# Regrouping of the semaphore declarations in a fused three-stage decoder kernel, with small clean-ups of unused names

A Trainium2 kernel in raw Bass, reviewed for correctness before it was run.

## The reference

~~~python
import numpy as np
import jax
import jax.numpy as jnp
def _softmax(x, axis=-1):
    return jax.nn.softmax(x, axis=axis)
def _gelu(x):
    return jax.nn.gelu(x, approximate=True)
def _silu(x):
    return jax.nn.silu(x)
def _sigmoid(x):
    return jax.nn.sigmoid(x)
def _layernorm(x, axis=-1, eps=1e-05):
    m = jnp.mean(x, axis=axis, keepdims=True)
    v = jnp.var(x, axis=axis, keepdims=True)
    return (x - m) / jnp.sqrt(v + eps)
def _scatter_add(tgt, idx, src, axis=0):
    return tgt.at[idx].add(src)
def _segment_sum(src, seg, n):
    return jax.ops.segment_sum(src, seg, n)
kernel_name = 'mk_decoder_postln_d1_seqx_r4_b71158'
def setup_inputs(seed: int=0):
    np.random.seed(seed)
    _w = jnp.asarray
    def _rec_inputs():
        import jax
        import jax.numpy as jnp
        _rk = jax.random.key(seed)
        x = 7.22e-05 + 1 * jax.random.normal(jax.random.fold_in(_rk, 1), (16, 256, 512), jnp.float32)
        _lenS = 256 - jax.random.randint(jax.random.fold_in(_rk, 7), (16,), 0, max(1, 256 // 4) + 1, jnp.int32)
        _lenS2 = 256 - jax.random.randint(jax.random.fold_in(_rk, 8), (16,), 0, max(1, 256 // 4) + 1, jnp.int32)
        _ctx_2048P = jax.random.normal(jax.random.fold_in(_rk, 11), (16, 16, 512), jnp.float32)
        _ctx_2048c = jax.random.dirichlet(jax.random.fold_in(_rk, 511), 0.3 * jnp.ones((16,), jnp.float32), (16, 256))
        _ctx_2048t = jnp.einsum('bsk,bkd->bsd', _ctx_2048c, _ctx_2048P)
        _ctx_2048t = _ctx_2048t * jax.lax.rsqrt(jnp.mean(jnp.square(_ctx_2048t)) + 1e-12) * 0.953939
        ctx_2048 = 4.13588e-05 + 0.999923 * (_ctx_2048t + 0.3 * jax.random.normal(jax.random.fold_in(_rk, 611), (16, 256, 512), jnp.float32))
        return (x, ctx_2048)
    x, ctx_2048 = _rec_inputs()
    def _L0_attn_setup():
        import jax, jax.numpy as jnp
        import numpy as np
        BATCH, SEQ, D_MODEL, N_HEADS, D_HEAD = (2, 512, 512, 16, 128)
        ATTN_SCALE = np.sqrt(D_HEAD).astype(np.float32)
        IGNORE = jnp.float32(-100000.0)
        key = jax.random.key(seed)
        ks = jax.random.split(key, 5)
        init = 1.0 / np.sqrt(D_MODEL)
        return {'x': jax.random.normal(ks[0], (BATCH, SEQ, D_MODEL), jnp.float32), 'W_Q': jax.random.normal(ks[1], (N_HEADS, D_MODEL, D_HEAD), jnp.float32) * init, 'W_K': jax.random.normal(ks[2], (N_HEADS, D_MODEL, D_HEAD), jnp.float32) * init, 'W_V': jax.random.normal(ks[3], (N_HEADS, D_MODEL, D_HEAD), jnp.float32) * init, 'W_O': jax.random.normal(ks[4], (N_HEADS, D_HEAD, D_MODEL), jnp.float32) * init, 'b_Q': jnp.zeros((N_HEADS, D_HEAD), jnp.float32), 'b_K': jnp.zeros((N_HEADS, D_HEAD), jnp.float32), 'b_V': jnp.zeros((N_HEADS, D_HEAD), jnp.float32), 'b_O': jnp.zeros((D_MODEL,), jnp.float32)}
    _L0_attn_all = _L0_attn_setup()
    _L0_attn_in = {k: v for k, v in _L0_attn_all.items() if k in ('W_Q', 'W_K', 'W_V', 'W_O', 'b_Q', 'b_K', 'b_V', 'b_O')}
    del _L0_attn_all
    def _L0_xattn_setup():
        import jax, jax.numpy as jnp
        import numpy as np
        B, S, DIM, HD = (4, 256, 512, 128)
        H = DIM // HD
        GN_EPS = 0.001
        def _decay_masks(n_heads, seq_len):
            gam = 1.0 - 2.0 ** (-5.0 - jnp.arange(n_heads, dtype=jnp.float32))
            idx = jnp.arange(seq_len, dtype=jnp.float32)
            expo = idx[None, :] - idx[:, None]
            D = jnp.where(expo[None, :, :] <= 0, gam[:, None, None] ** expo[None, :, :], 0.0)
            return D / jnp.sqrt(D.sum(axis=-1))[:, None, :]
        key = jax.random.key(seed)
        ks = jax.random.split(key, 8)
        x = jax.random.normal(ks[0], (B, S, DIM), dtype=jnp.float32)
        k = jax.random.normal(ks[1], (B, S, DIM), dtype=jnp.float32)
        v = jax.random.normal(ks[2], (B, S, DIM), dtype=jnp.float32)
        Wh = jax.random.normal(ks[3], (H, HD, HD), dtype=jnp.float32) / np.sqrt(HD)
        wg_w = jax.random.normal(ks[4], (DIM, DIM), dtype=jnp.float32) / np.sqrt(DIM)
        wo_w = jax.random.normal(ks[5], (DIM, DIM), dtype=jnp.float32) / np.sqrt(DIM)
        gn_gamma = jnp.ones((DIM,), dtype=jnp.float32)
        gn_beta = jnp.zeros((DIM,), dtype=jnp.float32)
        return {'x': x, 'k': k, 'v': v, 'Wh': Wh, 'wg_w': wg_w, 'wo_w': wo_w, 'gn_gamma': gn_gamma, 'gn_beta': gn_beta}
    _L0_xattn_all = _L0_xattn_setup()
    _L0_xattn_in = {k: v for k, v in _L0_xattn_all.items() if k in ('Wh', 'wg_w', 'wo_w', 'gn_gamma', 'gn_beta')}
    del _L0_xattn_all
    def _L0_ffn_setup():
        import jax, jax.numpy as jnp
        import numpy as np
        EPS = 1e-08
        def _quantize(w):
            gamma = jnp.mean(jnp.abs(w))
            return jnp.clip(jnp.round(w / (gamma + EPS)), -1.0, 1.0)
        def _bitlinear(x, w):
            return jnp.matmul(x, _quantize(w).T)
        key = jax.random.key(seed)
        k1, k2, k3, k4 = jax.random.split(key, 4)
        d, h = (512, 1408)
        x = jax.random.normal(k1, (4, 512, d), dtype=jnp.float32)
        w1 = jax.random.normal(k2, (h, d), dtype=jnp.float32)
        w2 = jax.random.normal(k3, (h, d), dtype=jnp.float32)
        w3 = jax.random.normal(k4, (d, h), dtype=jnp.float32)
        return {'x': x, 'w1': w1, 'w2': w2, 'w3': w3}
    _L0_ffn_all = _L0_ffn_setup()
    _L0_ffn_in = {k: v for k, v in _L0_ffn_all.items() if k in ('w1', 'w2', 'w3')}
    del _L0_ffn_all
    return {'x': x, 'ctx_2048': ctx_2048, 'L0_attn_W_Q': _L0_attn_in['W_Q'], 'L0_attn_W_K': _L0_attn_in['W_K'], 'L0_attn_W_V': _L0_attn_in['W_V'], 'L0_attn_W_O': _L0_attn_in['W_O'], 'L0_attn_b_Q': _L0_attn_in['b_Q'], 'L0_attn_b_K': _L0_attn_in['b_K'], 'L0_attn_b_V': _L0_attn_in['b_V'], 'L0_attn_b_O': _L0_attn_in['b_O'], 'L0_xattn_Wh': _L0_xattn_in['Wh'], 'L0_xattn_wg_w': _L0_xattn_in['wg_w'], 'L0_xattn_wo_w': _L0_xattn_in['wo_w'], 'L0_xattn_gn_gamma': _L0_xattn_in['gn_gamma'], 'L0_xattn_gn_beta': _L0_xattn_in['gn_beta'], 'L0_ffn_w1': _L0_ffn_in['w1'], 'L0_ffn_w2': _L0_ffn_in['w2'], 'L0_ffn_w3': _L0_ffn_in['w3']}
def reference(x, ctx_2048, L0_attn_W_Q, L0_attn_W_K, L0_attn_W_V, L0_attn_W_O, L0_attn_b_Q, L0_attn_b_K, L0_attn_b_V, L0_attn_b_O, L0_xattn_Wh, L0_xattn_wg_w, L0_xattn_wo_w, L0_xattn_gn_gamma, L0_xattn_gn_beta, L0_ffn_w1, L0_ffn_w2, L0_ffn_w3):
    import jax
    import jax.numpy as jnp
    def _L0_attn_ref(x, W_Q, W_K, W_V, W_O, b_Q, b_K, b_V, b_O):
        import jax, jax.numpy as jnp
        import numpy as np
        BATCH, SEQ, D_MODEL, N_HEADS, D_HEAD = (2, 512, 512, 16, 128)
        ATTN_SCALE = np.sqrt(D_HEAD).astype(np.float32)
        IGNORE = jnp.float32(-100000.0)
        q = jnp.einsum('bpd,hde->bphe', x, W_Q) + b_Q
        k = jnp.einsum('bpd,hde->bphe', x, W_K) + b_K
        v = jnp.einsum('bpd,hde->bphe', x, W_V) + b_V
        scores = jnp.einsum('bqhe,bkhe->bhqk', q, k) / ATTN_SCALE
        S = x.shape[1]
        causal = jnp.tril(jnp.ones((S, S), bool))
        scores = jnp.where(causal, scores, IGNORE)
        attn = jax.nn.softmax(scores, axis=-1)
        z = jnp.einsum('bkhe,bhqk->bqhe', v, attn)
        out = jnp.einsum('bqhe,hed->bqd', z, W_O) + b_O
        return out
    def _L0_xattn_ref(x, k, v, Wh, wg_w, wo_w, gn_gamma, gn_beta):
        import jax, jax.numpy as jnp
        import numpy as np
        B, S, DIM, HD = (4, 256, 512, 128)
        H = DIM // HD
        GN_EPS = 0.001
        def _decay_masks(n_heads, seq_len):
            gam = 1.0 - 2.0 ** (-5.0 - jnp.arange(n_heads, dtype=jnp.float32))
            idx = jnp.arange(seq_len, dtype=jnp.float32)
            expo = idx[None, :] - idx[:, None]
            D = jnp.where(expo[None, :, :] <= 0, gam[:, None, None] ** expo[None, :, :], 0.0)
            return D / jnp.sqrt(D.sum(axis=-1))[:, None, :]
        b, s, dim = x.shape
        h, hd, _ = Wh.shape
        xh = x.reshape(b, s, h, hd)
        kh = k.reshape(b, s, h, hd)
        vh = v.reshape(b, s, h, hd)
        Q = jnp.einsum('bshd,hde->bshe', xh, Wh)
        K = jnp.einsum('bshd,hde->bshe', kh, Wh)
        V = jnp.einsum('bshd,hde->bshe', vh, Wh)
        scores = jnp.einsum('bshe,bthe->bhst', Q, K) / jnp.sqrt(jnp.float32(hd))
        Dn = _decay_masks(h, s)
        masked = scores * Dn[None, :, :, :]
        A = jnp.maximum(jnp.abs(masked.sum(axis=0)), 1.0)
        O = jnp.einsum('hst,bthe->bshe', A, V).reshape(b, s, dim)
        mu = O.mean(axis=-1, keepdims=True)
        var = O.var(axis=-1, keepdims=True)
        Y = (O - mu) / jnp.sqrt(var + GN_EPS) * gn_gamma + gn_beta
        W = jax.nn.relu(x @ wg_w)
        return W * Y @ wo_w
    def _L0_ffn_ref(x, w1, w2, w3):
        import jax, jax.numpy as jnp
        import numpy as np
        EPS = 1e-08
        def _quantize(w):
            gamma = jnp.mean(jnp.abs(w))
            return jnp.clip(jnp.round(w / (gamma + EPS)), -1.0, 1.0)
        def _bitlinear(x, w):
            return jnp.matmul(x, _quantize(w).T)
        x1 = _bitlinear(x, w1)
        x2 = _bitlinear(x, w2)
        hidden = jax.nn.sigmoid(x1) * x2
        return _bitlinear(hidden, w3)
    x = _layernorm(x + _L0_attn_ref(x, L0_attn_W_Q, L0_attn_W_K, L0_attn_W_V, L0_attn_W_O, L0_attn_b_Q, L0_attn_b_K, L0_attn_b_V, L0_attn_b_O), axis=-1)
    x = _layernorm(x + _L0_xattn_ref(x, ctx_2048, ctx_2048, L0_xattn_Wh, L0_xattn_wg_w, L0_xattn_wo_w, L0_xattn_gn_gamma, L0_xattn_gn_beta), axis=-1)
    x = _layernorm(x + _L0_ffn_ref(x, L0_ffn_w1, L0_ffn_w2, L0_ffn_w3), axis=-1)
    return x
_drawn_inputs = setup_inputs
def setup_inputs(seed=0):
    import zlib
    import numpy as np
    out = dict(_drawn_inputs(seed))
    spreads = {'L0_attn_b_Q': (0.0, 0.1),
     'L0_attn_b_K': (0.0, 0.1),
     'L0_attn_b_V': (0.0, 0.1),
     'L0_attn_b_O': (0.0, 0.1),
     'L0_xattn_gn_gamma': (1.0, 0.2),
     'L0_xattn_gn_beta': (0.0, 0.1)}
    factors = {}
    for name, (base, spread) in spreads.items():
        noise = np.random.default_rng([zlib.crc32(name.encode()), seed]).standard_normal(out[name].shape)
        drawn = base * np.exp(spread * noise) if base else spread * noise
        out[name] = jnp.asarray(drawn.astype(out[name].dtype))
    for name, factor in factors.items():
        out[name] = (out[name] * factor).astype(out[name].dtype)
    return out
~~~

## The kernel before

This version passed the check below.

Parts that the change does not touch are left out, as marked.

~~~python
from contextlib import ExitStack
import concourse.bass as bass
from concourse import mybir
F32 = mybir.dt.float32
F32R = mybir.dt.float32r
ACT = mybir.ActivationFunctionType
ALU = mybir.AluOpType
AX_X = mybir.AxisListType.X
P = 128
BATCH, SEQ, DIM = 16, 256, 512
HEADS, DH = 16, 128
CH = DIM // P
TPB = SEQ // P
TILES = BATCH * TPB
GROUPS, GH = 4, 4
STEPS = BATCH * GH
UNITS = 16
RING = 4
KEYS = P + SEQ
MASKED = -1e30
LN_EPS = 1e-5
GN_EPS = 1e-3
XH = DIM // DH
PAIRS = BATCH // 2
FF = 1408
FC = FF // P
ABS_COLS = DIM * FF // P // (GROUPS * BATCH)
HALVES = (range(0, 2), range(2, 4))
SPLIT_LAST = ((0, 1, 2), (3, 4, 5), (6, 7), (8, 9))
SPLIT_FIRST = ((10, 11), (), (12, 13, 14, 15), ())
SPLIT_BEFORE = range(0, 10)
def after(events):
    return events + 1
class Batch:
    def __init__(self, c, it=0, hg=0):
        self.c, self.it, self.hg = c, it, hg
        self.slot = c % 2
        self.half = it + c // 2
        self.index = 2 * it + c
        at = c if isinstance(it, int) else None
        self.first, self.second, self.last = (at == 0), (at == 1), (at == BATCH - 1)
        self.all = BATCH * hg + self.index
        self.start = isinstance(self.all, int) and self.all < 2
        self.end = self.last and isinstance(hg, int) and hg == GROUPS - 1
    def next(self):
        return Batch(0, 0, self.hg + 1) if self.last else Batch(self.c + 1, self.it, self.hg)
    def prev(self):
        return Batch(BATCH - 1, 0, self.hg - 1) if self.first else Batch(self.c - 1, self.it, self.hg)
def over_batches(eng, body):
    body(Batch(0))
    with eng.Fori(0, (BATCH - 2) // 2) as it:
        body(Batch(1, it))
        body(Batch(2, it))
    body(Batch(BATCH - 1))
def over_batches_1(eng, body):
    body(Batch(0))
    with eng.Fori(0, (BATCH - 4) // 2) as it:
        body(Batch(1, it))
        body(Batch(2, it))
    for b in range(BATCH - 3, BATCH):
        body(Batch(b))
def over_groups(eng, body):
    def inner(hg):
        with eng.Fori(0, (BATCH - 2) // 2) as it:
            body(Batch(1, it, hg))
            body(Batch(2, it, hg))
        body(Batch(BATCH - 1, 0, hg))
    body(Batch(0))
    with eng.Fori(0, GROUPS - 1) as hg:
        inner(hg)
        body(Batch(0, 0, hg + 1))
    inner(GROUPS - 1)
def pick(tensor, n, count=1):
    if isinstance(n, int):
        return tensor[:, n, :] if count == 1 else tensor[:, n:n + count, :]
    found = tensor[:, bass.ds(n, count), :]
    return found.rearrange("p o n -> p (o n)") if count == 1 else found
def decoder_kernel(nc, t, out):
    with ExitStack() as ctx:
        def sb(name, shape, dt=F32, scope=ctx):
            return scope.enter_context(nc.sbuf_tensor(name, shape, dt))
        def sem(name):
            return ctx.enter_context(nc.semaphore(name))
        psum = ctx.enter_context(nc.psum_tensor("psum", [P, 8, 512], F32))
        bank = [psum[:, i, :] for i in range(8)]
        ps_q, ps_k, ps_v, ps_o, ps_s, ps_pt, ps_z = bank[:7]
# ... lines 87 to 135 left out
        wtot = sb("wtot", [P, 3], F32, cross_1)
        zeros = sb("zeros", [P, P], F32, cross_1)
        xq_hi = sb("xq_hi", [P, 2, XH, SEQ], F32R, cross_1)
        xq_lo = sb("xq_lo", [P, 2, XH, SEQ], F32R, cross_1)
        wx_raw = sb("wx_raw", [P, 2, XH * DH], F32, cross_1)
        decay = sb("decay", [P, XH, KEYS], F32, cross_1)
        a_raw = sb("a_raw", [P, XH, KEYS], F32, cross_1)
        g_hi = sb("g_hi", [P, XH, DH], F32R, cross_1)
        g_lo = sb("g_lo", [P, XH, DH], F32R, cross_1)
        cross_1.close()
        cross_2 = ExitStack()
        xv_hi = sb("xv_hi", [P, TPB, XH, 2, DH], F32R, cross_2)
        xv_lo = sb("xv_lo", [P, TPB, XH, 2, DH], F32R, cross_2)
        gate = sb("gate", [P, 4, DIM], F32, cross_2)
        y_raw = sb("y_raw", [P, 2, DIM], F32, cross_2)
        wyt_hi = sb("wyt_hi", [P, 2, CH, P], F32R, cross_2)
        wyt_lo = sb("wyt_lo", [P, 2, CH, P], F32R, cross_2)
        gamma = sb("gamma", [P, DIM], F32, cross_2)
        beta = sb("beta", [P, DIM], F32, cross_2)
        wgo_hi = sb("wgo_hi", [P, 2, CH, DIM], F32R, cross_2)
        unsplit = ExitStack()
        wgo_raw = sb("wgo_raw", [P, 2, CH, DIM], F32, unsplit)
        unsplit.close()
        wgo_lo = sb("wgo_lo", [P, 2, CH, DIM], F32R, cross_2)
        cross_2.close()
        cross.close()
        ffn = ExitStack()
        f_raw = sb("f_raw", [P, RING, 512], F32, ffn)
        xn2 = sb("xn2", [P, 2, TPB, DIM], F32, ffn)
        f_neg = sb("f_neg", [P, 2, 512], F32, ffn)
        sig = sb("sig", [P, 2, 512], F32, ffn)
        xt2_hi = sb("xt2_hi", [P, 2, CH, SEQ], F32R, ffn)
        xt2_lo = sb("xt2_lo", [P, 2, CH, SEQ], F32R, ffn)
        f_w = sb("f_w", [P, 3 * FC, 512], F32R, ffn)
        hid = sb("hid", [P, 2, 512], F32, ffn)
        hid_hi = sb("hid_hi", [P, 2, 512], F32R, ffn)
        hid_lo = sb("hid_lo", [P, 2, 512], F32R, ffn)
        y3 = sb("y3", [P, 4, DIM], F32, ffn)
        ffn.close()
        def bias_of(b, kind, h):
            column = (b.hg * 3 + kind) * GH + h
            return bias_all[:, column:column + 1] if isinstance(column, int) else bias_all[:, bass.ds(column, 1)]
        UNIT_V, UNIT_QK, UNIT_O = 0, 4, 12
        def unit_qk(kind, h):
            return UNIT_QK + 2 * h + kind
        s_const = sem("s_const")
        s_primed = sem("s_primed")
        s_wdma = [sem(f"s_wdma{i}") for i in range(RING)]
        s_xdma = [sem(f"s_xdma{i}") for i in range(2)]
        s_accin = [sem(f"s_accin{i}") for i in range(2)]
        progress = (s_bias, s_whi, s_wlo, s_x, s_q, s_k, s_v, s_o, s_scores, s_pt, s_z,
         s_qhi, s_khi, s_vhi, s_exp, s_pthi, s_zhi,
         s_max, s_qlo, s_klo, s_vlo, s_inv, s_norm, s_ptlo, s_zlo, s_acc, s_xhi) = tuple(
            sem(n) for n in
            "s_bias s_whi s_wlo s_x s_q s_k s_v s_o s_scores s_pt s_z "
            "s_qhi s_khi s_vhi s_exp s_pthi s_zhi "
            "s_max s_qlo s_klo s_vlo s_inv s_norm s_ptlo s_zlo s_acc s_xhi".split())
        s_out = sem("s_out")
        s_ctxdma = [sem(f"s_ctxdma{i}") for i in range(2)]
        s_const2, s_gdma = (sem(n) for n in "s_const2 s_gdma".split())
        s_wgo = [sem(f"s_wgo{i}") for i in range(2)]
        s_absdma = [sem(f"s_absdma{i}") for i in range(2)]
        s_fdma = [sem(f"s_fdma{i}") for i in range(RING)]
        names = ("s_bo s_bn s_aggr s_var s_rdev s_mean s_xn s_xt s_xthi s_xtlo s_ctxhi s_ctxlo s_xq s_xqhi s_xqlo s_xs "
                 "s_g s_ghi s_glo s_whsplit s_wh s_araw s_ahi s_alo s_back s_xv s_xvhi s_xvlo s_xo s_gate s_relu "
                 "s_yc s_ys s_wy s_wyt s_wythi s_wytlo s_xout s_res s_gohi s_golo s_abs s_ones "
                 "s_tot s_totps s_thr s_neg s_fw s_up s_sig s_hid s_hhi s_hlo s_down s_y3 s_y3n s_yout").split()
        (s_bo, s_bn, s_aggr, s_var, s_rdev, s_mean, s_xn, s_xt, s_xthi, s_xtlo, s_ctxhi, s_ctxlo, s_xq, s_xqhi, s_xqlo, s_xs,
         s_g, s_ghi, s_glo, s_whsplit, s_wh, s_araw, s_ahi, s_alo, s_back, s_xv, s_xvhi, s_xvlo, s_xo, s_gate,
         s_relu, s_yc, s_ys, s_wy, s_wyt, s_wythi, s_wytlo, s_xout, s_res, s_gohi, s_golo, s_abs, s_ones,
         s_tot, s_totps, s_thr, s_neg, s_fw, s_up, s_sig, s_hid, s_hhi, s_hlo, s_down, s_y3, s_y3n,
         s_yout) = later = tuple(sem(n) for n in names)
        block = ctx.enter_context(nc.Block())
        @block.sync
        def _(sp):
            def load_w(hg, u):
                if not (isinstance(hg, int) and hg * UNITS + u < RING):
                    sp.wait_ge(s_wlo, after(hg * UNITS + u - RING + 1))
                sp.dma_start(w_raw[:, u % RING, :], pick(t["w_attn"].rearrange("u p n -> p u n"), hg * UNITS + u)
                             ).then_inc(s_wdma[u % RING], 16)
            def load_abs(b):
                if not b.start:
                    sp.wait_ge(s_abs, after(b.all - 1))
                sp.dma_start(w_abs[:, b.slot, :], pick(t["w_abs"].rearrange("b p n -> p b n"), b.all)
                             ).then_inc(s_absdma[b.slot], 16)
            def load_residual(b):
                if not b.start:
                    sp.wait_ge(s_accin[b.slot], 16 * b.half)
                sp.dma_start(pick(acc, TPB * b.index, TPB), pick(t["x"], TPB * b.index, TPB)
                             ).then_inc(s_accin[b.slot], 16)
            def load_x(b, residual):
                if not b.start:
                    sp.wait_ge(s_x, after(b.all - 1))
                sp.dma_start(x_raw[:, b.slot, :], pick(t["xT"].rearrange("b p n -> p b n"), b.index)
                             ).then_inc(s_xdma[b.slot], 16)
                if residual:
                    load_residual(b)
            def inner_x(hg, residual):
                with sp.Fori(0, (BATCH - 2) // 2) as it:
                    for c in (2, 3):
                        load_x(Batch(c, it, hg), residual)
                        load_abs(Batch(c, it, hg))
            def ahead(hg):
                for u in range(RING):
                    load_w(hg + 1, u)
                load_x(Batch(0, 0, hg + 1), False)
                load_abs(Batch(0, 0, hg + 1))
                load_x(Batch(1, 0, hg + 1), False)
                for u in range(RING, UNITS):
                    load_w(hg + 1, u)
                load_abs(Batch(1, 0, hg + 1))
            load_x(Batch(0), False)
            for u in range(2):
                load_w(0, u)
            for dst, src in ((bias_all, "biases"), (ident, "identity"), (mask, "causal"), (bo_rows, "b_o")):
                sp.dma_start(dst[:, :], t[src]).then_inc(s_const, 16)
                if src == "biases":
                    load_w(0, 2)
                    load_w(0, 3)
            load_residual(Batch(0))
            sp.wait_ge(s_primed, 2)
            for u in range(RING, UNITS):
                load_w(0, u)
# ... lines 259 to 267 left out
            inner_x(GROUPS - 1, False)
            sp.wait_ge(s_k, after(GROUPS * STEPS))
            for dst, src in ((wx_raw, "w_head"), (decay, "decay")):
                sp.dma_start(dst[:, :, :], t[src]).then_inc(s_const2, 16)
            def load_ctx(n, b):
                if not isinstance(n, int) or n >= 2:
                    sp.wait_ge(s_ctxlo, after(n - 1))
                sp.dma_start(ctx_raw[:, b.slot, :], pick(t["ctxT"].rearrange("b p n -> p b n"), b.index)
                             ).then_inc(s_ctxdma[b.slot], 16)
            def pass_1(b):
                load_ctx(b.index, b)
                if b.first:
                    sp.wait_ge(s_acc, after(GROUPS * TILES))
                    sp.dma_start(wgo_raw[:, 0, :, :], t["w_gate"]).then_inc(s_wgo[0], 16)
                elif b.last:
# ... lines 283 to 285 left out
            load_ctx(BATCH + 1, Batch(1))
            sp.wait_ge(s_xs, after(BATCH))
            sp.wait_ge(s_alo, after(1))
            for dst, src in ((gamma, "gamma"), (beta, "beta")):
                sp.dma_start(dst[:, :], t[src]).then_inc(s_gdma, 16)
            with sp.Fori(0, PAIRS - 1) as p:
                load_ctx(2 * p + BATCH + 2, Batch(2, p))
                load_ctx(2 * p + BATCH + 3, Batch(3, p))
            sp.wait_ge(s_xv, after(4 * PAIRS))
            for u in range(3 * FC):
                if u >= RING:
                    sp.wait_ge(s_fw, after(u - RING + 1))
                sp.dma_start(f_raw[:, u % RING, :], t["w_ffn"][u, :, :]).then_inc(s_fdma[u % RING], 16)
            def store(p):
                for k in range(4):
                    sp.wait_ge(s_y3n, after(4 * p + k + 1))
                    sp.dma_start(pick(out, 4 * p + k), y3[:, k, :]).then_inc(s_yout, 16)
            with sp.Fori(0, PAIRS) as p:
                store(p)
            sp.wait_ge(s_yout, after(16 * TILES))
        @block.gpsimd
        def _(pool):
# ... lines 308 to 311 left out
            def split_x(b):
                pool.wait_ge(s_xdma[b.slot], (PAIRS * b.hg + b.half + 1) * 16)
                if not b.start:
                    pool.wait_ge(s_k, after(GH * (b.all - 1)))
                hi = x_hi[:, b.slot, :, :].rearrange("p c n -> p (c n)")
                pool.nop(nofuse=True)
                nc.gpsimd.tensor_copy(hi, x_raw[:, b.slot, :]).then_inc(s_xhi, 1)
                pool.wait_ge(s_xhi, after(b.all + 1))
                nc.gpsimd.tensor_tensor(out=x_lo[:, b.slot, :, :].rearrange("p c n -> p (c n)"),
                                        in0=x_raw[:, b.slot, :], in1=hi.bitcast(F32),
                                        op=ALU.subtract).then_inc(s_x, 1)
            def add_bo(b):
                pool.wait_ge(s_accin[b.slot], 16 * (b.half + 1))
                for tt in range(TPB):
                    a = pick(acc, TPB * b.index + tt)
                    nc.gpsimd.tensor_tensor(out=a, in0=a, in1=bo_rows[:, :], op=ALU.add).then_inc(s_bo, 1)
            def group_0(b):
                if b.first:
                    pool.wait_ge(s_const, 64)
                    pool.wait_ge(s_x, after(1))
                add_bo(b)
                if not b.last:
                    split_x(b.next())
            over_batches(pool, group_0)
            power_all = bo_rows[:, 0:TILES].rearrange("p (t o) -> p t o", o=1)
            pool.wait_ge(s_bo, after(TILES))
            for constant in power_all, power[:, :, :]:
                nc.gpsimd.memset(constant, -0.5).then_inc(s_ones, 1)
            with pool.Fori(1, GROUPS) as hg:
                split_x(Batch(0, 0, hg))
# ... lines 342 to 344 left out
                split_x(Batch(BATCH - 1, 0, hg))
            def inverse_1(first, last):
                pool.wait_ge(s_mean, after(last))
                st = stats[0][:, TPB * first:TPB * last, 1:2]
                return nc.gpsimd.tensor_tensor(out=st, in0=st, in1=power_all[:, 0:TPB * (last - first), :], op=ALU.pow)
            pool.wait_ge(s_ones, after(2))
            inverse_1(0, BATCH - 2)
            pool.wait_ge(s_acc, after(GROUPS * TILES))
            for constant, value in ((ones_r[:, :].bitcast(F32), 1.0), (zeros[:, :], 0.0)):
                nc.gpsimd.memset(constant, value).then_inc(s_ones, 1)
            inverse_1(BATCH - 2, BATCH).then_inc(s_rdev, 1)
            def inverse_root(n, k, count, out_ap):
                pool.wait_ge(s_var, after(n + 1))
                nc.gpsimd.tensor_tensor(out=out_ap, in0=variance[:, k:k + count, :], in1=power[:, 0:count, :],
                                        op=ALU.pow).then_inc(s_rdev, 1)
            def stat_column(which, tile, count, column):
                st = stats[which][:, tile:tile + count, :] if isinstance(tile, int) else \
                    stats[which][:, bass.ds(tile, count), :]
                return st[:, :, column:column + 1]
            def ctx_split(n, b):
                pool.wait_ge(s_ctxhi, after(n + 1))
                nc.gpsimd.tensor_tensor(out=ctx_lo[:, b.slot, :, :].rearrange("p c n -> p (c n)"),
                                        in0=ctx_raw[:, b.slot, :],
                                        in1=ctx_hi[:, b.slot, :, :].rearrange("p c n -> p (c n)").bitcast(F32),
                                        op=ALU.subtract).then_inc(s_ctxlo, 1)
            def wgo_split(i):
                pool.wait_ge(s_gohi, after(i + 1))
                nc.gpsimd.tensor_tensor(out=wgo_lo[:, i, :, :], in0=wgo_raw[:, i, :, :],
                                        in1=wgo_hi[:, i, :, :].bitcast(F32), op=ALU.subtract).then_inc(s_golo, 1)
            def pass_1(b):
                ctx_split(b.index, b)
# ... lines 376 to 396 left out
        def _(pe):
# ... lines 398 to 564 left out
            def gate_rows(p, k, parts=range(2)):
# ... lines 566 to 573 left out
                if parts[-1] == 1:
                    mm.then_inc(s_gate, 1)
            def rows_3(p, j):
                pe.wait_ge(s_xn, after(2 * p + 2 * BATCH + j + 1))
                transpose_rows(xn2, j, 2 - 2 * j)
            def turn_wy(p, k):
                pe.wait_ge(s_wy, after(4 * p + k + 1))
                for c in range(CH):
                    mm = pe.transpose(bank[2 + k % 2][:, c * P:(c + 1) * P], gate[:, k, c * P:(c + 1) * P],
                                      ident[:, :])
                mm.then_inc(s_wyt, 1)
            def cross_output(p, k):
                pe.wait_ge(s_wytlo, after(4 * p + k + 1))
                if k == 1:
                    pe.wait_ge(s_relu, after(4 * p + 4))
                elif k:
                    pe.wait_ge(s_res, after(4 * p + k - 1))
                for c in range(CH):
                    mm = mm3(bank[1 - k % 2], [x[:, k % 2, c, :] for x in (wyt_hi, wyt_lo)],
                             [x[:, 1, c, :] for x in (wgo_hi, wgo_lo)], c == 0, c == CH - 1)
                mm.then_inc(s_xout, 1)
            pe.wait_ge(s_xtlo, after(BATCH))
            rows_2(0, 0)
            cross_scores(Batch(BATCH - 1))
            pe.wait_ge(s_wh, after(1))
            pe.wait_ge(s_xqlo, after(BATCH))
            cross_values(0, 0, 0)
            cross_values(0, 0, 1)
            pe.wait_ge(s_xtlo, after(BATCH + 1))
            rows_2(0, 1)
            pe.wait_ge(s_xvlo, after(2))
            cross_values(0, 1, 0)
            cross_values(0, 1, 1)
            pe.wait_ge(s_xtlo, after(BATCH + 2))
            pe.wait_ge(s_alo, after(1))
            pe.wait_ge(s_golo, after(1))
            def pass_2(p, more):
                pe.wait_ge(s_xvlo, after(4 * p + 4))
                pe.wait_ge(s_yc, after(4 * p))
                cross_mix(p, 0)
                cross_mix(p, 1)
                gate_rows(p, 0)
                pe.wait_ge(s_xtlo, after(2 * p + BATCH + 2))
                if more:
                    cross_values(p + 1, 0, 0)
                    cross_values(p + 1, 0, 1)
                gate_rows(p, 1)
                if more:
                    pe.wait_ge(s_xvlo, after(4 * p + 6))
                    rows_2(p + 1, 0)
                gate_rows(p, 2)
                if more:
                    pe.wait_ge(s_xtlo, after(2 * p + BATCH + 3))
                    cross_values(p + 1, 1, 0)
                    cross_values(p + 1, 1, 1)
                gate_rows(p, 3, [0])
                if more:
                    pe.wait_ge(s_xvlo, after(4 * p + 8))
                turn_wy(p, 0)
                gate_rows(p, 3, [1])
                turn_wy(p, 1)
                pe.wait_ge(s_golo, after(2))
                cross_output(p, 0)
                turn_wy(p, 2)
# ... lines 638 to 640 left out
                if more:
                    pe.wait_ge(s_wytlo, after(4 * p + 4))
                    rows_2(p + 1, 1)
                else:
                    pe.wait_ge(s_wytlo, after(4 * PAIRS))
                    rows_3(0, 0)
                cross_output(p, 3)
            with pe.Fori(0, PAIRS - 1) as p:
                pass_2(p, True)
            pass_2(PAIRS - 1, False)
            def up(p, f, first):
                if first:
                    pe.wait_ge(s_fw, after(3 * f + 2))
                if f >= 2:
                    pe.wait_ge(s_hid, after(FC * p + f - 1))
                else:
                    pe.wait_ge(s_xtlo, after(2 * p + 2 * BATCH + 2))
                for m in range(2):
                    for c in range(CH):
                        w = f_w[:, 3 * f + m, c * P:(c + 1) * P]
                        for i, x in enumerate((xt2_hi, xt2_lo)):
                            mm = pe.matmul(bank[f % 2 * 2 + m].rearrange("p (j n) -> p j n", j=2), w, x[:, :, c, :],
                                           start=(c == 0 and i == 0), stop=(c == CH - 1 and i == 1),
                                           skip_group_check=True)
                mm.then_inc(s_up, 1)
            def down(p, f, first):
                if first:
                    pe.wait_ge(s_fw, after(3 * f + 3))
                pe.wait_ge(s_hlo, after(FC * p + f + 1))
                if f == 0:
                    pe.wait_ge(s_y3, after(4 * p))
                for k in range(4):
                    for i, x in enumerate((hid_hi, hid_lo)):
                        mm = pe.matmul(bank[4 + k], x[:, f % 2, k * P:(k + 1) * P], f_w[:, 3 * f + 2, :],
                                       start=(f == 0 and i == 0), stop=(f == FC - 1 and i == 1),
                                       skip_group_check=True)
                mm.then_inc(s_down, 1)
            pe.wait_ge(s_res, after(TILES))
            rows_3(0, 1)
            pe.wait_ge(s_thr, after(1))
            def pass_3(p, first, more):
                for f in range(FC):
                    up(p, f, first)
                    if more and f == FC - 1:
                        pe.wait_ge(s_hid, after(FC * p + FC - 1))
                        rows_3(p + 1, 0)
                    if f >= 1:
                        down(p, f - 1, first)
                if more:
                    pe.wait_ge(s_hid, after(FC * p + FC))
                    rows_3(p + 1, 1)
                down(p, FC - 1, first)
# ... lines 693 to 695 left out
            pass_3(PAIRS - 1, False, False)
        SCALE = float(DH) ** -0.5
        @block.scalar
        def _(act):
            def split_w(hg, u):
                act.wait_ge(s_wdma[u % RING], (hg * (UNITS // RING) + u // RING + 1) * 16)
                if not isinstance(hg, int) or hg:
                    if u >= UNIT_O:
                        act.wait_ge(s_o, after(hg * TILES))
                    elif UNIT_V <= u < UNIT_V + CH:
                        act.wait_ge(s_v, after(hg * TILES))
                    else:
                        act.wait_ge(s_k, after(hg * STEPS - GH + (u - UNIT_QK) // 2 + 1))
                nc.scalar.copy(w_hi[:, u, :], w_raw[:, u % RING, :]).then_inc(s_whi, 1)
            def qk_hi(b, h, part):
                n = GH * b.all + h
                act.wait_ge(s_k if part else s_q, after(n + 1))
                act.nop(nofuse=True)
                nc.scalar.activation((k_hi if part else q_hi)[:, :], (ps_k if part else ps_q)[:, 0:SEQ],
                                     ACT.Identity, bias=bias_of(b, part, h)
                                     ).then_inc(s_khi if part else s_qhi, 1)
            def v_split(b, tt):
                act.wait_ge(s_v, after(TPB * b.all + tt + 1))
                nc.scalar.copy(v_hi[:, b.slot, tt, :], ps_v[:, :]).then_inc(s_vhi, 1)
            def exps(b, h):
                n = GH * b.all + h
                act.wait_ge(s_max, after(TPB * (n + 1)))
                nc.scalar.activation(probs[:, 0:P], ps_s[:, 0:P], ACT.Exp, bias=negmax[:, 0:1], scale=-1.0,
                                     accum_out=rowsum[:, 0:1])
                nc.scalar.activation(probs[:, P:KEYS], ps_s[:, P:KEYS], ACT.Exp, bias=negmax[:, 1:2],
                                     scale=-1.0, accum_out=rowsum[:, 1:2]).then_inc(s_exp, 1)
            def pt_split(b, h):
                n = GH * b.all + h
                act.wait_ge(s_pt, after(n + 1))
                nc.scalar.copy(pt_hi[:, :], ps_pt[:, 0:KEYS]).then_inc(s_pthi, 1)
            def z_split(b, h):
                n = GH * b.all + h
                act.wait_ge(s_z, after(n + 1))
                act.nop(nofuse=True)
                nc.scalar.activation(z_hi[:, b.slot, h, :], ps_z[:, 0:SEQ], ACT.Identity,
                                     bias=bias_of(b, 2, h)).then_inc(s_zhi, 1)
            def sum_abs(b):
                act.wait_ge(s_absdma[b.slot], (PAIRS * b.hg + b.half + 1) * 16)
                for m in range(3):
                    piece = w_abs[:, b.slot, m * ABS_COLS:(m + 1) * ABS_COLS]
                    mm = nc.scalar.activation(piece, piece, ACT.Abs, accum_out=pick(wsum, b.all)[:, m:m + 1])
                mm.then_inc(s_abs, 1)
            act.wait_ge(s_primed, 1)
            act.wait_ge(s_xdma[0], 16)
            nc.scalar.copy(x_hi[:, 0, :, :].rearrange("p c n -> p (c n)"), x_raw[:, 0, :]).then_inc(s_xhi, 1)
            for u in SPLIT_BEFORE[:6]:
                split_w(0, u)
            act.wait_ge(s_const, 64)
            act.wait_ge(s_primed, 2)
            for tt in range(TPB):
                v_split(Batch(0), tt)
            qk_hi(Batch(0), 0, 0)
            qk_hi(Batch(0), 0, 1)
            for u in SPLIT_BEFORE[6:]:
                split_w(0, u)
            def attend(b):
                for h in range(GH):
                    exps(b, h)
                    if not (b.end and h + 1 == GH):
                        nb, nh = (b, h + 1) if h + 1 < GH else (b.next(), 0)
                        qk_hi(nb, nh, 0)
                        qk_hi(nb, nh, 1)
                    pt_split(b, h)
                    for u in SPLIT_FIRST[h] if b.first else ():
                        split_w(b.hg, u)
                    for u in SPLIT_LAST[h] if b.last and not b.end else ():
                        split_w(b.hg + 1, u)
                    if h >= TPB and not b.end:
                        v_split(b.next(), h - TPB)
                    z_split(b, h)
                    if h == 1:
                        sum_abs(b)
            over_groups(act, attend)
            act.wait_ge(s_acc, after(GROUPS * TILES))
            act.wait_ge(s_const2, 32)
            def ctx_split(n, b):
                act.wait_ge(s_ctxdma[b.slot], (n // 2 + 1) * 16 if isinstance(n, int) else
                            (b.half + 1) * 16 if n is b.index else (b.half + 1 + PAIRS) * 16)
                nc.scalar.copy(ctx_hi[:, b.slot, :, :].rearrange("p c n -> p (c n)"), ctx_raw[:, b.slot, :]
                               ).then_inc(s_ctxhi, 1)
            def split_banks(hi, base, done):
                nc.scalar.copy(hi, psum[:, base:base + 2, :]).then_inc(done, 1)
            def xt_split(n, slot, base):
                act.wait_ge(s_xt, after(n + 1))
                split_banks(xt_hi[:, slot, :, :].rearrange("p (a c) n -> p a (c n)", a=2), base, s_xthi)
            def xq_split(b):
                act.wait_ge(s_xq, after(b.index + 1))
                if not b.start:
                    act.wait_ge(s_xs, after(b.index - 1))
                split_banks(xq_hi[:, b.slot, :, :].rearrange("p (a h) n -> p a (h n)", a=2), 2, s_xqhi)
            act.wait_ge(s_g, after(1))
            nc.scalar.copy(g_hi[:, :, :].rearrange("p h e -> p (h e)"), bank[2]).then_inc(s_ghi, 1)
            nc.scalar.copy(wh_hi[:, :, :].rearrange("p h e -> p (h e)"), wx_raw[:, 0, :]).then_inc(s_whsplit, 1)
            xt_split(0, 0, 0)
            def pass_1(b):
                if not b.start:
                    act.wait_ge(s_xs, after(b.index - 1))
                ctx_split(b.index, b)
                if not b.last:
                    if not b.first:
                        act.wait_ge(s_xq, after(b.index))
                    xt_split(b.next().index, b.next().slot, 0)
                xq_split(b)
                if isinstance(b.index, int) and b.index == BATCH - 3:
                    wgo_split(0)
            def wgo_split(i):
                act.wait_ge(s_wgo[i], 16)
                nc.scalar.copy(wgo_hi[:, i, :, :], wgo_raw[:, i, :, :]).then_inc(s_gohi, 1)
            over_batches_1(act, pass_1)
            act.wait_ge(s_xs, after(BATCH - 1))
            ctx_split(BATCH, Batch(0))
            act.wait_ge(s_xq, after(BATCH - 1))
            xt_split(BATCH, 0, 0)
            act.wait_ge(s_xs, after(BATCH))
            ctx_split(BATCH + 1, Batch(1))
            act.wait_ge(s_araw, after(3))
            nc.scalar.copy(a_hi[:, :, :], a_raw[:, :, :]).then_inc(s_ahi, 1)
            def xv_split(p, j, tt):
                act.wait_ge(s_xv, after(4 * p + 2 * j + tt + 1))
                act.wait_ge(s_xo, after(2 * p))
                nc.scalar.copy(xv_hi[:, tt, :, j, :], bank[2 + tt].rearrange("p (h e) -> p h e", h=XH)
                               ).then_inc(s_xvhi, 1)
            def keep_rows(n, rows, j, p):
                act.wait_ge(s_xn, after(n + 1))
                nc.scalar.copy(pick(acc, 4 * p + 2 * j, TPB), rows[:, j, :, :]).then_inc(s_back, 1)
            def xt2_split(p, j):
                act.wait_ge(s_xt, after(2 * p + 2 * BATCH + j + 1))
                split_banks(xt2_hi[:, j, :, :].rearrange("p (a c) n -> p a (c n)", a=2), 2 - 2 * j, s_xthi)
            def relu(p, k):
                act.wait_ge(s_gate, after(4 * p + k + 1))
                act.wait_ge(s_wyt, after(4 * p))
                nc.scalar.activation(gate[:, k, :], bank[0], ACT.Relu).then_inc(s_relu, 1)
            def wyt_split(p, k):
                act.wait_ge(s_wyt, after(4 * p + k + 1))
                act.wait_ge(s_xout, after(4 * p + k - 1) if k else after(4 * p))
                nc.scalar.copy(wyt_hi[:, k % 2, :, :].rearrange("p c n -> p (c n)"), bank[2 + k % 2]
                               ).then_inc(s_wythi, 1)
            for tt in range(TPB):
                xv_split(0, 0, tt)
# ... lines 840 to 845 left out
            def pass_2(p, more):
                if more:
                    for j in range(2):
                        act.wait_ge(s_xv, after(4 * p + 2 * j + 2))
                        ctx_split(2 * p + BATCH + 2 + j, Batch(2 + j, p))
                relu(p, 0)
# ... lines 852 to 872 left out
            def hidden(p, f):
                n = FC * p + f
                act.wait_ge(s_up, after(n + 1))
                act.wait_ge(s_hid, after(n - min(f, 1)))
                nc.scalar.activation(sig[:, f % 2, :], bank[f % 2 * 2], ACT.Sigmoid).then_inc(s_sig, 1)
                act.wait_ge(s_hid, after(n + 1))
                act.wait_ge(s_down, after(n - min(f, 1)))
                nc.scalar.copy(hid_hi[:, f % 2, :], hid[:, f % 2, :]).then_inc(s_hhi, 1)
            for j in range(2):
                xt2_split(0, j)
# ... lines 883 to 895 left out
        def _(dve):
            def split_w(hg, u):
                dve.wait_ge(s_whi, after(hg * UNITS + u + 1))
                nc.vector.tensor_tensor(out=w_lo[:, u, :], in0=w_raw[:, u % RING, :],
                                        in1=w_hi[:, u, :].bitcast(F32), op=ALU.subtract).then_inc(s_wlo, 1)
            def low(out_ap, ps, bias_ap, hi_ap, done):
                nc.vector.scalar_tensor_tensor(out=out_ap, in0=ps, scalar=bias_ap, in1=hi_ap.bitcast(F32),
                                               op0=ALU.add, op1=ALU.subtract).then_inc(done, 1)
            def qk_lo(b, h, part):
                n = GH * b.all + h
                dve.wait_ge(s_khi if part else s_qhi, after(n + 1))
                low((k_lo if part else q_lo)[:, :], (ps_k if part else ps_q)[:, 0:SEQ], bias_of(b, part, h),
                    (k_hi if part else q_hi)[:, :], s_klo if part else s_qlo)
# ... lines 909 to 1254 left out
def kernel(**inputs):
# ... lines 1256 to 1303 left out
    for name, a in arrays.items():
        a = _np.ascontiguousarray(a)
        feed[f"in_{name}"] = a
        t[name] = nc.dram_tensor(f"in_{name}", a.shape, _mybir.dt.from_np(a.dtype), kind="ExternalInput").ap()
    out = nc.dram_tensor("out_0", (BATCH, SEQ, DIM), F32, kind="ExternalOutput").ap()
# ... lines 1309 to 1312 left out
~~~

## The change

The kernel hand-synchronises five engines with about a hundred semaphores, and this version tidies how they are made. A helper `events` creates named semaphores in small stage-by-stage groups and appends them to one of two collections, `progress` and `later`. Each semaphore gets a starting count of one, which `after()` accounts for. Names no longer needed (`s_bias`, `s_out`, `Batch.second`) are dropped, and a variable in `sum_abs` is renamed. The schedule and the arithmetic are meant to stay as they were.

~~~diff
--- before.py
+++ after.py
@@ -37,9 +37,9 @@
         self.slot = c % 2
         self.half = it + c // 2
         self.index = 2 * it + c
         at = c if isinstance(it, int) else None
-        self.first, self.second, self.last = (at == 0), (at == 1), (at == BATCH - 1)
+        self.first, self.last = (at == 0), (at == BATCH - 1)
         self.all = BATCH * hg + self.index
         self.start = isinstance(self.all, int) and self.all < 2
         self.end = self.last and isinstance(hg, int) and hg == GROUPS - 1
     def next(self):
@@ -177,35 +177,43 @@
             return bias_all[:, column:column + 1] if isinstance(column, int) else bias_all[:, bass.ds(column, 1)]
         UNIT_V, UNIT_QK, UNIT_O = 0, 4, 12
         def unit_qk(kind, h):
             return UNIT_QK + 2 * h + kind
+        s_primed = sem("s_primed")
         s_const = sem("s_const")
-        s_primed = sem("s_primed")
         s_wdma = [sem(f"s_wdma{i}") for i in range(RING)]
         s_xdma = [sem(f"s_xdma{i}") for i in range(2)]
+        s_absdma = [sem(f"s_absdma{i}") for i in range(2)]
         s_accin = [sem(f"s_accin{i}") for i in range(2)]
-        progress = (s_bias, s_whi, s_wlo, s_x, s_q, s_k, s_v, s_o, s_scores, s_pt, s_z,
-         s_qhi, s_khi, s_vhi, s_exp, s_pthi, s_zhi,
-         s_max, s_qlo, s_klo, s_vlo, s_inv, s_norm, s_ptlo, s_zlo, s_acc, s_xhi) = tuple(
-            sem(n) for n in
-            "s_bias s_whi s_wlo s_x s_q s_k s_v s_o s_scores s_pt s_z "
-            "s_qhi s_khi s_vhi s_exp s_pthi s_zhi "
-            "s_max s_qlo s_klo s_vlo s_inv s_norm s_ptlo s_zlo s_acc s_xhi".split())
-        s_out = sem("s_out")
+        s_const2, s_gdma = sem("s_const2"), sem("s_gdma")
         s_ctxdma = [sem(f"s_ctxdma{i}") for i in range(2)]
-        s_const2, s_gdma = (sem(n) for n in "s_const2 s_gdma".split())
         s_wgo = [sem(f"s_wgo{i}") for i in range(2)]
-        s_absdma = [sem(f"s_absdma{i}") for i in range(2)]
         s_fdma = [sem(f"s_fdma{i}") for i in range(RING)]
-        names = ("s_bo s_bn s_aggr s_var s_rdev s_mean s_xn s_xt s_xthi s_xtlo s_ctxhi s_ctxlo s_xq s_xqhi s_xqlo s_xs "
-                 "s_g s_ghi s_glo s_whsplit s_wh s_araw s_ahi s_alo s_back s_xv s_xvhi s_xvlo s_xo s_gate s_relu "
-                 "s_yc s_ys s_wy s_wyt s_wythi s_wytlo s_xout s_res s_gohi s_golo s_abs s_ones "
-                 "s_tot s_totps s_thr s_neg s_fw s_up s_sig s_hid s_hhi s_hlo s_down s_y3 s_y3n s_yout").split()
-        (s_bo, s_bn, s_aggr, s_var, s_rdev, s_mean, s_xn, s_xt, s_xthi, s_xtlo, s_ctxhi, s_ctxlo, s_xq, s_xqhi, s_xqlo, s_xs,
-         s_g, s_ghi, s_glo, s_whsplit, s_wh, s_araw, s_ahi, s_alo, s_back, s_xv, s_xvhi, s_xvlo, s_xo, s_gate,
-         s_relu, s_yc, s_ys, s_wy, s_wyt, s_wythi, s_wytlo, s_xout, s_res, s_gohi, s_golo, s_abs, s_ones,
-         s_tot, s_totps, s_thr, s_neg, s_fw, s_up, s_sig, s_hid, s_hhi, s_hlo, s_down, s_y3, s_y3n,
-         s_yout) = later = tuple(sem(n) for n in names)
+        def events(names, among):
+            made = [sem(n) for n in names.split()]
+            among.extend(made)
+            return made
+        progress, later = [], []
+        s_xhi, s_x, s_whi, s_wlo = events("s_xhi s_x s_whi s_wlo", progress)
+        s_q, s_qhi, s_qlo, s_k, s_khi, s_klo = events("s_q s_qhi s_qlo s_k s_khi s_klo", progress)
+        s_v, s_vhi, s_vlo = events("s_v s_vhi s_vlo", progress)
+        s_scores, s_max, s_exp, s_inv, s_norm = events("s_scores s_max s_exp s_inv s_norm", progress)
+        s_pt, s_pthi, s_ptlo, s_z, s_zhi, s_zlo = events("s_pt s_pthi s_ptlo s_z s_zhi s_zlo", progress)
+        s_o, s_acc = events("s_o s_acc", progress)
+        s_bo, s_abs, s_ones = events("s_bo s_abs s_ones", later)
+        s_bn, s_aggr, s_mean, s_var, s_rdev, s_xn, s_back = events(
+            "s_bn s_aggr s_mean s_var s_rdev s_xn s_back", later)
+        s_xt, s_xthi, s_xtlo = events("s_xt s_xthi s_xtlo", later)
+        s_ctxhi, s_ctxlo, s_gohi, s_golo = events("s_ctxhi s_ctxlo s_gohi s_golo", later)
+        s_g, s_ghi, s_glo, s_whsplit, s_wh = events("s_g s_ghi s_glo s_whsplit s_wh", later)
+        s_xq, s_xqhi, s_xqlo, s_xs = events("s_xq s_xqhi s_xqlo s_xs", later)
+        s_araw, s_ahi, s_alo = events("s_araw s_ahi s_alo", later)
+        s_xv, s_xvhi, s_xvlo, s_xo = events("s_xv s_xvhi s_xvlo s_xo", later)
+        s_yc, s_ys, s_gate, s_relu, s_wy = events("s_yc s_ys s_gate s_relu s_wy", later)
+        s_wyt, s_wythi, s_wytlo, s_xout, s_res = events("s_wyt s_wythi s_wytlo s_xout s_res", later)
+        s_tot, s_totps, s_thr, s_neg, s_fw = events("s_tot s_totps s_thr s_neg s_fw", later)
+        s_up, s_sig, s_hid, s_hhi, s_hlo, s_down = events("s_up s_sig s_hid s_hhi s_hlo s_down", later)
+        s_y3, s_y3n, s_yout = events("s_y3 s_y3n s_yout", later)
         block = ctx.enter_context(nc.Block())
         @block.sync
         def _(sp):
             def load_w(hg, u):
@@ -737,10 +745,10 @@
             def sum_abs(b):
                 act.wait_ge(s_absdma[b.slot], (PAIRS * b.hg + b.half + 1) * 16)
                 for m in range(3):
                     piece = w_abs[:, b.slot, m * ABS_COLS:(m + 1) * ABS_COLS]
-                    mm = nc.scalar.activation(piece, piece, ACT.Abs, accum_out=pick(wsum, b.all)[:, m:m + 1])
-                mm.then_inc(s_abs, 1)
+                    last = nc.scalar.activation(piece, piece, ACT.Abs, accum_out=pick(wsum, b.all)[:, m:m + 1])
+                last.then_inc(s_abs, 1)
             act.wait_ge(s_primed, 1)
             act.wait_ge(s_xdma[0], 16)
             nc.scalar.copy(x_hi[:, 0, :, :].rearrange("p c n -> p (c n)"), x_raw[:, 0, :]).then_inc(s_xhi, 1)
             for u in SPLIT_BEFORE[:6]:
~~~

## The check

The check is the build for the chip, then a run in the instruction-level simulator with its race detector on. The run must end, and the outputs must be finite and agree with the reference within bounds. The ways it can end:

A. it passes
B. a data race: two accesses to the same memory (SBUF, PSUM or DRAM) that nothing orders, a PSUM bank conflict among them
C. a semaphore race: a wait that different increments can meet, or an increment or clear that is not ordered with a wait and can change what the wait sees
D. deadlock or hang: instructions wait on each other for ever, whether the build finds the cycle, the simulator stops, or the run times out
E. NaN or inf turns up in an output or on the way
F. wrong values: finite, but they differ from the reference by more than the check allows
G. a read of memory that was never written or still holds another tile's data, or an access out of bounds
H. the build refuses the kernel: no space, an operand or instruction that the hardware rules do not allow, or a check of the builder such as low-precision accumulation
I. the chip stops the program with an error

## The review, before the run

**Membership of the two groups (highest risk).** `after(events)` returns `events + 1`, so a progress semaphore that misses its starting count leaves its waits one short, and the kernel hangs. One listed twice would let waits pass early.

- `progress` had 27 names. The new groups hold 4+6+3+5+6+2 = 26. Compared name by name, only `s_bias` is gone.
- `later` had 16+15+12+14 = 57 names. The new groups hold 3+7+3+4+5+4+3+4+5+5+5+6+3 = 57. Every old name appears once, including the easily lost `s_back`, `s_whsplit`, `s_ones`, `s_abs` and `s_yout`.
- No name moved between the groups. That matters because ScalarE starts after `act.wait_ge(s_primed, 1)` and only later waits for `s_primed` at 2.

**Unpacking order.** A swapped pair would exchange two semaphores' names everywhere, which is harmless if consistent. A wrong count would raise an error at build. In every `events(...)` call the left side and the string match in order and length, for example `s_bn, s_aggr, s_mean, s_var, s_rdev, s_xn, s_back`.

**Order of the starting increments.** The order inside each group changes. ScalarE's first increments of `s_xhi` and `s_whi` follow `s_primed >= 1`. VectorE's first `s_wlo` follows `dve.wait_ge(s_whi, after(...))`, which is 2 for the first unit and so needs ScalarE's increment. The visible early chains thus start behind the whole first group, whatever its inner order. SP waits for `s_primed` 2 before loading units 4 to 15. ScalarE waits for it before `v_split(Batch(0), ...)`, hence before its first `s_abs`. No new pair of unordered increments appears.

**Tuples became lists.** The consumer of `progress` and `later` is probably in the four omitted lines at the head of the GpSimd block. A nested loop over the two groups, with an increment of `s_primed` after each, fits that space and accepts lists. Concatenation with a tuple or hashing would notice the change, and a fixed index such as `progress[0]` would notice the new order.

**Removed names.** `s_bias`, `s_out` and `Batch.second` are read nowhere in the visible code. The bias load counts on `s_const`, whose four DMAs give the 64 that ScalarE and GpSimd wait for. The final drain uses `s_yout`: 16·TILES plus the starting 1, against `after(16 * TILES)`. Those two jobs leave the removed semaphores without a purpose. A use in omitted lines would raise a Python error at build.

**Other semaphores.** `s_primed`, `s_absdma`, `s_const2` and `s_gdma` only move and keep their list sizes (2 for `s_absdma`). The total falls from 107 to 105, well under the 256 per NeuronCore stated in the Trainium skill's "Trainium Kernel Development and Optimization". DMA increments of 16 and their waits are untouched.

**`sum_abs`.** `last` is local to the function and does not disturb `b.last`. It is assigned in all three trips, and `last.then_inc(s_abs, 1)` still signals once per batch on the third activation. `load_abs` still waits `after(b.all - 1)` before it reuses a slot.

**Name clashes.** The local function `events` does not affect the parameter of the global `after`. Closures read the semaphores by the same names. `names` is no longer a local of the kernel, and no visible line uses it outside the old declarations.

**Buffers, banks, numerics.** No tensor, address pattern, PSUM bank, matmul flag or loop bound changes. The orderings that passed before still stand.

**Least trust.** The place that deserves least is the omitted code that consumes `progress` and `later`, together with possible omitted uses of the three dropped names. A miss there would most likely stop the build.

Chances: A 94%, B 0.5%, C 1%, D 1%, E 0.2%, F 0.5%, G 0.3%, H 2.3%, I 0.2%.

Forecast: A.

## The result

The version passed the check.

## Which parts matter

Each of these was run through the same check:

- the change without its part at lines 41 to 41 (from `self.first, self.second, self.last = (at == 0), (at == 1), (at == BATC`) of the kernel before: passed the check
- the change without its part at lines 181 to 207 (from `s_const = sem("s_const")`) of the kernel before: passed the check
- the change without its part at lines 741 to 742 (from `mm = nc.scalar.activation(piece, piece, ACT.Abs, accum_out=pick(wsum, `) of the kernel before: passed the check

## Why

The change touches no tensor, bank, matmul flag or loop bound. The main ways it could break are the starting counts, the order of the starting increments, or a name that some other line still needs.

**Group membership.** `after(events)` returns `events + 1`, so a semaphore waited on through it must start one above its real events. The old `progress` held 27 names and the new groups hold 4+6+3+5+6+2 = 26; only `s_bias` is gone. The old `later` held 16+15+12+14 = 57 and the new groups hold 57, name for name.

A forgotten starting count would hang the run on any semaphore whose last wait asks for all its events. For `s_y3n` the last store waits `sp.wait_ge(s_y3n, after(4 * p + k + 1))`, which is 33 at p = 7, k = 3. If the 32 tiles give 32 increments, only a start of one reaches 33. Not run.

**Which group a name is in.** ScalarE begins after `act.wait_ge(s_primed, 1)` and waits for 2 only later. Had `s_whi` slipped from `progress` into `later`, its starting increment could have come after ScalarE's first splits. VectorE's wait on it for unit 0 is `after(0 * UNITS + 0 + 1)` = 2. Two splits, or one split plus the start, could then both have met that wait. Not run. `s_whi`, `s_xhi`, `s_x` and `s_wlo` all stay in `progress`.

**Order inside a group.** The order in which the semaphores are made changes. On ScalarE and SP the visible early work on these semaphores starts after the relevant value of `s_primed`, and the run with the race detector on passed with the new order. The lines that raise the starting counts and `s_primed` are left out above, so the exact mechanism is inferred from `after` and the waits.

**Unpacking.** Each left-hand list matches its string in length and order. A wrong length would raise in Python. Two names swapped within one call would only exchange labels, since both are made alike and used consistently.

**Removed names.** `s_bias`, `s_out` and `Batch.second` have no visible reader. The build and run of the whole version passed, so no executed line needs them. The bias load is counted in `s_const`: four DMAs of 16 give the 64 that ScalarE and GpSimd wait for. The final drain is `sp.wait_ge(s_yout, after(16 * TILES))`: 32 stores of 16, plus the start, make 513.

**Moved semaphores.** `s_primed`, `s_absdma`, `s_const2` and `s_gdma` keep their number and their waits. The total goes from 107 to 105, below the 256 per NeuronCore that the Trainium skill's first page, "Trainium Kernel Development and Optimization", gives.

**`sum_abs`.** `last` is a local name assigned in all three trips, and `last.then_inc(s_abs, 1)` signals once, on the third activation, as `mm` did. It is separate from `b.last`.

**The partial runs.** Each of the three parts was taken back on its own and each result passed. So none of the three is needed to cover for another. These runs do not test any slip inside the semaphore block, because that block was taken back as one part.

## On a chip

The regrouping adds no new operation, but the Trainium skill's DMA page says a DMA semaphore must be 0 at its first DMA use, while `s_yout` takes DMA increments of 16 and, by its `after(16 * TILES)` wait, appears to start at one. The kernel before had the same pattern, and no run on a chip is shown, so whether it matters there stays open.

## The review in hindsight

The forecast was right. The deciding step was the name-by-name comparison: 26 of the 27 old `progress` names remain with only `s_bias` gone, all 57 `later` names remain, and no name moves between groups. The check of `s_primed` at 1 and 2 addressed the other serious risk as far as the visible lines allow. The omitted consumer of the two groups, together with omitted uses of the removed names, was given as the place of least trust, most likely to stop the build; neither failed.

One sentence is unsupported: "One listed twice would let waits pass early." The helper runs `sem(n)` for every entry of the string and appends the result. A repeated name would therefore ask for a second semaphore, and the Python name would be bound to one of the two. Whether the builder refuses that, or returns the same object, is not shown. Unless it returns the same object, no semaphore would get two starting counts. The point did not matter here, since no name repeats.

## What to carry to other kernels

When semaphore declarations are regrouped, compare the old and new sets by name and by count, and check which starting group each falls in. Then check every unpacking for length and order. Where waits are offset by a starting count, work out one last wait in numbers, such as 33 for 32 events, to see what a lost start would do. For names that are dropped, find which other semaphore now carries the job they might have had.
